# A change to a kernel

A Trainium2 kernel in raw Bass. Each change is traced through the code before it is run; then its result is given, and at the end why.

## The inputs

From the reference program:

~~~python
kernel_name = 'mk_flamingo_gated_d2_seqx_r4_4aa9a5'
~~~

The reference program's inputs, by name, type and shape:

~~~text
x: float32 [16, 256, 256]
ctx_768: float32 [16, 256, 192]
mask_BxS2_bk0: bool [16, 256]
g_xattn: float32 [2]
g_ffn: float32 [2]
L0_xattn_ln_x_g: float32 [192]
L0_xattn_ln_x_b: float32 [192]
L0_xattn_ln_l_g: float32 [256]
L0_xattn_ln_l_b: float32 [256]
L0_xattn_qn_g: float32 [64]
L0_xattn_kn_g: float32 [64]
L0_xattn_Wq: float32 [256, 256]
L0_xattn_Wkv: float32 [512, 192]
L0_xattn_Wlkv: float32 [512, 256]
L0_xattn_Wo: float32 [256, 256]
L0_xattn_bo: float32 [256]
L0_ffn_Wg: float32 [8, 256]
L0_ffn_W1: float32 [8, 352, 256]
L0_ffn_W2: float32 [8, 352, 256]
L0_ffn_W3: float32 [8, 256, 352]
L0_ffn_Ws1: float32 [352, 256]
L0_ffn_Ws2: float32 [352, 256]
L0_ffn_Ws3: float32 [256, 352]
L1_xattn_Wq: float32 [256, 256]
L1_xattn_bq: float32 [256]
L1_xattn_Wk: float32 [192, 256]
L1_xattn_bk: float32 [256]
L1_xattn_Wv: float32 [192, 256]
L1_xattn_bv: float32 [256]
L1_ffn_w_red: float32 [256, 16]
L1_ffn_wg: float32 [8, 16]
L1_ffn_W1: float32 [8, 256, 512]
L1_ffn_b1: float32 [8, 512]
L1_ffn_W2: float32 [8, 512, 256]
L1_ffn_b2: float32 [8, 256]
~~~

## The kernel

This version passes the check below. Parts that the changes do not touch are left out, as marked.

~~~python
import itertools
import numpy as np
import concourse.bass as bass
from concourse import mybir
from contextlib import ExitStack
F32 = mybir.dt.float32
F16 = mybir.dt.float16
I32 = mybir.dt.int32
U8 = mybir.dt.uint8
ALU = mybir.AluOpType
ACT = mybir.ActivationFunctionType
AX = mybir.AxisListType
ds = bass.ds
P = 128
B, S, C = 16, 256, 256
DC = 192
H, D = 4, 64
T = S // P
KC = C // P
# ... lines 20 to 111 left out
def phase_constants(nc, a, g):
    with ExitStack() as c:
# ... lines 114 to 116 left out
        with nc.Block() as block:
# ... lines 118 to 126 left out
            def _(v):
# ... lines 128 to 133 left out
                v.memset(g["headsel"][0:D, 0:1], 1.0)
                v.memset(g["padding"][:, NUMBER:NUMBER + 1], float(NTOK))
                v.memset(g["headsel"][D:P, 1:2], 1.0)
# ... lines 137 to 185 left out
class NextWeights:
# ... lines 187 to 199 left out
    def load(self, eng, i, q):
        if not isinstance(i, int) or i >= 4:
# ... lines 202 to 217 left out
def count(value):
    return max(value, 0) if isinstance(value, int) else value
def within(i, n):
    return not isinstance(i, int) or 0 <= i < n
# ... lines 222 to 230 left out
class Route:
    def __init__(self, nc, g, c, tag, K, SL, PR, RUN, rows, wg):
# ... lines 233 to 246 left out
        self.ex = sb("exps", [P, T, E + 1])
# ... lines 248 to 341 left out
    def act_exp(self, act, n):
        act.wait_ge(self.shifted_ready, n + 1)
        act.activation(self.ex[:], self.d[:], ACT.Exp).then_inc(self.exp_ready, 1)
# ... lines 345 to 443 left out
        self.after, self.part, self.more = take(self.routed, E1), take(self.routed, E1), take(E, NT)
        self.tiota, self.tf, self.jiota, self.jf = take(tiles, dt=I32), take(tiles), take(NT, dt=I32), take(NT)
        self.cnt, self.nt, self.before, self.base, self.steps = take(E), take(E), take(E1), take(E1), take(E1)
# ... lines 447 to 460 left out
        tf, jf, cnt, more, nt, before, base, steps = self.tf, self.jf, self.cnt, self.more, self.nt, self.before, self.base, self.steps
        after, part, row, ex = self.after, self.part, self.row, self.ex
# ... lines 463 to 495 left out
def phase_attn0(nc, a, g):
    NS1 = DC - P
    with ExitStack() as c:
        sb = lambda n, s, d=F32: c.enter_context(nc.sbuf_tensor(f"a0_{n}", s, d))
        pb = lambda n: c.enter_context(nc.psum_tensor(f"a0_{n}", [P, 512], F32))
# ... lines 501 to 503 left out
        PASSES = ((0, 0), (0, 1), (1, 0))
        CTX_PASSES = [(0, x, w) for x, w in PASSES] + [(1, 0, 0), (1, 0, 1)]
# ... lines 506 to 508 left out
        gains, gmax, gneg = sb("gain_rows", [P, 2, D]), sb("gain_bound", [P, 1]), sb("gain_products", [P, D])
        masku, maskf, bias = sb("mask_bytes", [P, B * T], U8), sb("mask_bias", [P, B, T]), sb("latent_bias", [P, 1])
# ... lines 511 to 516 left out
        qs, sq = sb("q_tokens", [P, T * H, D]), sb("q_squares", [P, T * H, D])
# ... lines 518 to 522 left out
        qTs = [halves(f"q_cols{p}", [P, 2, S]) for p in range(2)]
        kT = sb("k_cols", [P, 2, 2 * S])
        kTs = [halves(f"k_cols{p}", [P, 2, 2 * S]) for p in range(2)]
        va = [sb(f"v_ones{p}", [P, 4, H, D + 1]) for p in range(2)]
        pm = [sb(f"probs{i}", [P, 4, S]) for i in range(2)]
# ... lines 528 to 532 left out
        wl, wc = (x[:].rearrange("p j s -> p (j s)").rearrange("p (k c) -> p k c", k=KC) for x in pm)
        RB = [pb("front0"), pb("front1")]
        TA, TB = pb("tail_cols"), pb("tail_rows")
        SC = [pb("scores0"), pb("scores1")]
        O = [pb("out0"), pb("out1")]
        rt = Route(nc, g, c, "r0", 2, g["SL0"], g["PR0"], g["RUN0"], g["z0"], wg)
        weights, table, dummies_padded = Weights(nc, g, a, c), Table(nc, g, c, 0, [x[:].rearrange("p j s -> p (j s)") for x in (pm[0], pm[1], ksq)]), sem("dummies_padded")
# ... lines 540 to 546 left out
        scores, exps, pv = sem("scores"), sem("exps"), sem("pv")
        s2_on, s2_turned, s2_cols, s2_wo, s2_read = (sem(f"s2_{x}") for x in ("on", "turned", "cols", "wo", "read"))
        w_high, w_low, s1_high, s1_low, k_low, q_low, o_low = (sem(x) for x in ("w_high", "w_low", "s1_high", "s1_low", "k_low", "q_low", "o_low"))
        split = [(wq[:], [x[:] for x in wqs]), (wc[:, 0, :], [x[:, 0, :] for x in wcs]), (wc[0:NS1, 1, :], [x[0:NS1, 1, :] for x in wcs]),
# ... lines 551 to 553 left out
        loads = [(cols[:], a["cols0"]), (wq[:], a["wq0"].rearrange("(k p) f -> p k f", p=P)), (wo[:], a["wo0"].rearrange("(k p) f -> p k f", p=P)),
# ... lines 555 to 558 left out
                 (gains[:].rearrange("p k d -> p (k d)"), a["gains"].rearrange("(o n) -> o n", o=1).to_broadcast([P, 2 * D])),
                 (masku[:], a["mask"])]
        n_consts = 16 * len(loads)
        with nc.Block() as block:
            @block.sync
            def _(sp):
# ... lines 565 to 572 left out
                def step(n, q):
                    if within(n + 3, B):
                        load(n + 3, 1 - q)
                    if isinstance(n, int) and n == 2:
                        pad_dummies(sp, g, g["z0"], DUMMY0, dummies_padded)
                    if isinstance(n, int) and n == -3:
# ... lines 579 to 584 left out
                over_batches(sp, -3, step, B - 4)
                table.pad(sp, range(0, E, 2))
                table.finish(sp)
                rt.finish(sp, True)
                sp.wait_ge(dummies_padded, 16 * E)
            @block.gpsimd
            def _(pool):
                def rstd(m):
                    ch = Chain(pool, p1, m * P1)
                    pool.wait_ge(s1_stats, m + 1)
                    ch.link(pool.tensor_tensor(r1[:], mv[:, :, 1], g["epst"][:], ALU.add))
                    ch.link(pool.tensor_tensor(r1[:], r1[:], g["mhalf"][:, 0:4], ALU.pow))
                    ch.link(pool.tensor_tensor(r2[:], mv[:, 0:T, 1], r1[:, 0:T], ALU.mult))
                    ch.link(pool.tensor_tensor(r2[:], r2[:], r1[:, 0:T], ALU.mult))
                    ch.link(pool.tensor_tensor(r2[:], r2[:], g["epst"][:, 0:T], ALU.add))
                    ch.link(pool.tensor_tensor(r2[:], r2[:], g["mhalf"][:, 0:T], ALU.pow))
                    ch.link(pool.tensor_tensor(r1[:, 0:T], r1[:, 0:T], r2[:], ALU.mult))
                    pool.sem_inc(s1_rstd, 1)
                    assert ch.n == P1, ch.n
                def squares(m, i):
                    if i == 0:
                        pool.wait_ge(s1_ssk, count(m))
                    pool.wait_ge(freed_act, 3 * m + 2 + i)
                    pool.tensor_tensor(ksq[:, i, :], kT[:, i, :], kT[:, i, :], ALU.mult).then_inc(s1_ksq, 1)
                def q_scales(m):
                    pool.wait_ge(s1_qn, count(m))
                    pool.wait_ge(s1_ssq, m + 1)
                    pool.tensor_tensor(rq[:], ss[:, 0:8], g["mhalf"][:, 0:8], ALU.pow).then_inc(s1_rq, 1)
                def k_scales(m, p):
                    pool.wait_ge(exps, count(16 * (m - 1)))
                    pool.wait_ge(s1_ss, m + 1)
                    pool.tensor_tensor(rr[p][:], ss[:, 8:24], g["mhalf"][:, 0:16], ALU.pow).then_inc(s1_rr, 1)
                def step(n, q):
                    if within(n + 2, B):
                        rstd(n + 2)
                    if within(n + 1, B):
                        q_scales(n + 1)
                        squares(n + 1, 0)
                    if within(n - 1, B):
                        rt.pool_rstd(pool, n - 1)
                    if within(n + 1, B):
                        squares(n + 1, 1)
                        k_scales(n + 1, 1 - q)
                    if isinstance(n, int) and n == B + 1:
                        pool.wait_ge(pv, 8 * B)
                        table.pool_iotas(pool)
                    if within(n - 2, B):
                        rt.pool_scatter(pool, n - 2, q)
                    if within(n - 1, B):
                        rt.pool_z_low(pool, n - 1, 1 - q)
                over_batches(pool, -2, step)
            @block.scalar
            def _(act):
                act.wait_ge(consts_in, n_consts)
                for w, halved in split:
                    act.activation(halved[0], w, ACT.Copy, scale=WSCALE).then_inc(w_high, 1)
                act.activation(wcs[0][NS1:P, 1, :], wc[0:NS1, 1, :], ACT.Copy, scale=WSCALE).then_inc(w_high, 1)
                def front_lat_cols(m):
                    act.wait_ge(v_done, count(m))
                    act.wait_ge(s1_turned, 2 * m + 1)
                    for k in range(KC):
                        ins = act.activation(lT[:, k, :], RB[0][:, k * S:(k + 1) * S], ACT.Identity, bias=lnb[:, k:k + 1], scale=lng[:, k:k + 1])
                    ins.then_inc(s1_cols, 1)
                def front_ctx_cols(m):
                    act.wait_ge(s1_turned, 2 * m + 2)
                    for k, (o, w) in enumerate(CTX_CHUNKS):
                        ins = act.activation(cT[0:w, k, :], RB[1][0:w, k * S:(k + 1) * S], ACT.Identity, bias=cnb[0:w, k:k + 1], scale=cng[0:w, k:k + 1])
                    ins.then_inc(s1_cols, 1)
                def front_lat_high(m):
                    act.wait_ge(s1_cols, 2 * m + 1)
                    act.activation(lTs[0][:], lT[:], ACT.Copy).then_inc(s1_high, 1)
                def front_ctx_high(m):
                    act.wait_ge(s1_cols, 2 * m + 2)
                    for k, (o, w) in enumerate(CTX_CHUNKS):
                        ins = act.activation(cTs[0][0:w, k, :], cT[0:w, k, :], ACT.Copy)
                    ins.then_inc(s1_high, 1)
                def front_q_tokens(m):
                    act.wait_ge(s1_qn, count(m))
                    act.wait_ge(proj_ready, 4 * m + 1)
                    act.activation(qs[:].rearrange("p h d -> p (h d)"), RB[0][:], ACT.Copy, scale=1.0 / WSCALE).then_inc(freed_act, 1)
                def front_k(m, p, i):
                    if i == 0:
                        act.wait_ge(s1_ksq, count(2 * m))
                        act.wait_ge(scores, count(8 * (m - 1)))
                    act.wait_ge(proj_ready, 4 * m + 2 + i)
                    act.activation(kT[:, i, :], RB[1 - i][:], ACT.Copy, scale=1.0 / WSCALE)
                    act.activation(kTs[p][0][:, i, :], RB[1 - i][:], ACT.Copy, scale=1.0 / WSCALE).then_inc(freed_act, 1)
                def front_q(m, p):
                    act.wait_ge(s1_qturned, m + 1)
                    act.activation(qTs[p][0][:].rearrange("p k s -> p (k s)"), RB[1][:], ACT.Copy, scale=gqk[:, 0:1]).then_inc(s1_qT, 1)
                def exps_of(m, p, i):
                    pair, jt = divmod(i, 4)
                    act.wait_ge(pv, count(8 * m + i - 3))
                    act.wait_ge(scores, 8 * m + i + 1)
                    if i == 0:
                        act.wait_ge(s1_rr, m + 1)
                    act.sem_inc(g["carried_a"], 1)
# ... lines 682 to 688 stand in the diff
                    act.wait_ge(s2_turned, m + 1)
                    act.activation(onTs[0][:].rearrange("p k s -> p (k s)"), TA[:], ACT.Copy).then_inc(s2_cols, 1)
                def step(n, q):
                    core, front, tail = within(n, B), within(n + 1, B), within(n - 1, B)
                    if core:
                        exps_of(n, q, 0)
                    if front:
                        front_lat_high(n + 1)
                    if core:
                        exps_of(n, q, 1)
                    if tail:
                        tail_cols(n - 1)
                    if front:
                        front_ctx_cols(n + 1)
                    if core:
                        exps_of(n, q, 2)
                    if front:
                        front_ctx_high(n + 1)
                        front_q_tokens(n + 1)
                    if core:
                        exps_of(n, q, 3)
                    if within(n - 2, B):
                        rt.act_exp(act, n - 2)
                    if within(n + 1, weights.parts):
                        weights.high(act, n + 1, 1 - q)
                    if front:
                        front_k(n + 1, 1 - q, 0)
                    if core:
                        exps_of(n, q, 4)
                    if front:
                        front_k(n + 1, 1 - q, 1)
                    if core:
                        exps_of(n, q, 5)
                        exps_of(n, q, 6)
                    if tail:
                        rt.act_cols(act, n - 1, TA[:].rearrange("p (k s) -> p k s", k=KC))
                    if core:
                        exps_of(n, q, 7)
                    if tail:
                        rt.act_z_high(act, n - 1, 1 - q, True)
                    if isinstance(n, int) and n == -1:
                        act.wait_ge(consts_ready, 1)
                    if front:
                        front_q(n + 1, 1 - q)
                    if within(n + 2, B):
                        front_lat_cols(n + 2)
                over_batches(act, -2, step)
                table.pad(act, range(1, E, 2))
            @block.vector
            def _(v):
                def split_weights():
                    for i, (w, halved) in enumerate(split):
                        v.wait_ge(w_high, i + 1)
                        v.scalar_tensor_tensor(halved[1], w, WSCALE, halved[0], ALU.mult, ALU.subtract).then_inc(w_low, 1)
                def constants():
                    v.wait_ge(consts_in, n_consts)
                    ch = Chain(v, const_step)
                    ch.link(v.tensor_scalar(gate64[:], g["gate"][:, 0:1], 1.0 / WSCALE, None, ALU.mult))
                    ch.link(v.scalar_tensor_tensor(gqk[:], gqk[:], D ** -0.5, knraw[:], ALU.mult, ALU.mult))
                    ch.link(v.tensor_tensor(gneg[:], gains[:, 0, :], gains[:, 1, :], ALU.mult))
                    ch.link(v.tensor_reduce(gmax[:], gneg[:], AX.X, ALU.max, apply_absolute_value=True))
                    ch.link(v.tensor_scalar(bias[:], gmax[:], -(D ** 0.5), None, ALU.mult))
                    v.wait_ge(w_high, len(split) + 1)
                    v.memset(wcs[1][NS1:P, 1, :], 0.0).then_inc(w_low, 1)
                    ch.link(v.tensor_copy(maskf[:].rearrange("p b t -> p (b t)"), masku[:]))
                    ch.link(v.tensor_scalar(maskf[:], maskf[:], BIG, -BIG, ALU.mult, ALU.add))
                    ch.link(v.tensor_scalar(maskf[:], maskf[:], bias[:, 0:1], None, ALU.add))
                    ch.link(v.tensor_scalar(bo[:], bo[:], g["gate"][:, 0:1], None, ALU.mult))
                    for p in range(2):
                        ch.mark(v.memset(va[p][:, :, :, D:D + 1], 1.0))
                    ch.wait()
                    v.sem_inc(consts_ready, 3)
                chains = {}
                def pre_stats(m, p, i):
                    if i == 0:
                        chains["front"] = Chain(v, d0, m * D0)
                        v.wait_ge(landed[p], (m - p) * 16 + 32)
                        v.sem_inc(g["carried_v"], 1)
                    ch = chains["front"]
                    if i < 2:
                        ch.mark(v.bn_stats(st[:, 2 + i, :], cin[p][:, i, :]))
                    else:
                        ch.mark(v.bn_stats(st[:, i - 2, :], XRTile(g["XR"], m)[:, i - 2, :]))
                def pre_mean_var(m):
                    chains["front"].wait()
                    v.sem_inc(g["carried_v"], 1)
                    for t in range(4):
                        ins = v.bn_aggr(mv[:, t, :], st[:, t, :])
                    ins.then_inc(s1_stats, 1)
                def pre_norm(m, p, i):
                    if i == 0:
                        v.wait_ge(s1_turned, count(2 * m))
                        v.wait_ge(s1_rstd, m + 1)
                        v.sem_inc(g["carried_v"], 1)
                    if i < 2:
                        v.tensor_scalar(cn[:, i, :], cin[p][:, i, :], mv[:, 2 + i, 0:1], r1[:, 2 + i:3 + i], ALU.subtract, ALU.mult)
                    else:
                        ins = v.tensor_scalar(xn[:, i - 2, :], XRTile(g["XR"], m)[:, i - 2, :], mv[:, i - 2, 0:1], r1[:, i - 2:i - 1], ALU.subtract, ALU.mult)
                        if i == 3:
                            ins.then_inc(s1_norm, 1)
                def front_lat_low(m):
                    v.wait_ge(s1_high, 2 * m + 1)
                    v.tensor_tensor(lTs[1][:], lT[:], lTs[0][:], ALU.subtract).then_inc(s1_low, 1)
                def front_ctx_low(m):
                    v.wait_ge(s1_high, 2 * m + 2)
                    v.tensor_tensor(cTs[1][:, 0, :], cT[:, 0, :], cTs[0][:, 0, :], ALU.subtract)
                    v.tensor_tensor(cTs[0][NS1:P, 1, :], cT[0:NS1, 1, :], cTs[0][0:NS1, 1, :], ALU.subtract).then_inc(s1_low, 1)
                def front_k_low(m, p, i):
                    v.wait_ge(freed_act, 3 * m + 2 + i)
                    v.tensor_tensor(kTs[p][1][:, i, :], kT[:, i, :], kTs[p][0][:, i, :], ALU.subtract).then_inc(k_low, 1)
                def front_q_low(m, p):
                    v.wait_ge(s1_qT, m + 1)
                    v.scalar_tensor_tensor(qTs[p][1][:].rearrange("p k s -> p (k s)"), RB[1][:], gqk[:, 0:1],
                                           qTs[p][0][:].rearrange("p k s -> p (k s)"), ALU.mult, ALU.subtract).then_inc(q_low, 1)
                def tail_o_low(m):
                    v.wait_ge(s2_cols, m + 1)
                    v.tensor_tensor(onTs[1][:].rearrange("p k s -> p (k s)"), TA[:], onTs[0][:].rearrange("p k s -> p (k s)"), ALU.subtract).then_inc(o_low, 1)
                def front_squares(m, p):
# ... lines 807 to 811 left out
                    ch.mark(v.tensor_scalar(ss[:, 0:8], ss[:, 0:8], 1.0 / D, 1e-16, ALU.mult, ALU.max))
                    ch.wait()
                    v.sem_inc(s1_ssq, 1)
                def front_v(m, p, i):
                    v.tensor_scalar(va[p][:, 2 * i:2 * i + 2, :, 0:D].rearrange("p j h d -> p (j h) d"),
                                    RB[1 - i][:].rearrange("p (x d) -> p x d", d=D), 1.0 / WSCALE, None, ALU.mult).then_inc(freed_dve, 1)
                def front_sums(m):
                    ch = chains["front1"]
                    v.wait_ge(s1_rr, count(m))
                    ch.link(v.tensor_scalar(ss[:, 8:24], KSUM, 1.0 / D, 1e-16, ALU.mult, ALU.max))
                    v.sem_inc(s1_ss, 1)
                    assert ch.n == D1, ch.n
                def front_qn(m):
                    v.wait_ge(s1_qturned, count(m))
                    v.wait_ge(s1_rq, m + 1)
                    v.tensor_tensor(qn[:].rearrange("p t (h d) -> p (t h) d", d=D), qs[:], rq[:].unsqueeze(2).to_broadcast([P, 8, D]),
                                    ALU.mult).then_inc(s1_qn, 1)
                ov = [O[t][:, 0:H * (D + 1)].rearrange("p (h e) -> p h e", h=H) for t in range(T)]
                def tail_rsum(m):
                    ch = chains["tail"] = Chain(v, d2, m * D2)
                    v.wait_ge(pv, 8 * m + 8)
                    for t in range(T):
                        ch.mark(v.reciprocal(rs[:, t, :], ov[t][:, :, D]))
                def tail_on(m):
                    chains["tail"].wait()
                    v.wait_ge(s2_turned, count(m))
                    for t in range(T):
                        ins = v.tensor_tensor(on[:, t, :].rearrange("p (h d) -> p h d", h=H), ov[t][:, :, 0:D],
                                              rs[:, t, :].unsqueeze(2).to_broadcast([P, H, D]), ALU.mult)
# ... lines 841 to 850 left out
                def step(n, q):
                    front, tail = within(n + 1, B), within(n - 1, B)
                    m = n - 1
                    if isinstance(n, int) and n == -1:
                        split_weights()
                    def beside(i):
# ... lines 857 to 860 left out
                        elif front and i == 2:
# ... lines 862 to 868 left out
                        elif front and i == 9:
# ... lines 870 to 875 left out
                    if isinstance(n, int) and n == B + 1:
                        table.vector_numbers(v)
                    if isinstance(n, int) and n == -1:
                        constants()
                    if front:
# ... lines 881 to 883 left out
                    if front:
# ... lines 885 to 895 left out
                    if front:
                        front_k_low(n + 1, 1 - q, 1)
                        front_qn(n + 1)
                        v.wait_ge(pv, count(8 * n))
                        v.wait_ge(proj_ready, 4 * n + 8)
                        front_v(n + 1, 1 - q, 0)
                        v.wait_ge(s1_ssk, n + 2)
                        front_sums(n + 1)
                    if front:
                        v.wait_ge(v_done, n + 2)
                        front_v(n + 1, 1 - q, 1)
                    if within(n + 1, weights.parts):
                        weights.low(v, n + 1, 1 - q)
                    if front:
                        front_q_low(n + 1, 1 - q)
                over_batches(v, -2, step)
                table.vector_table(v)
            @block.tensor
            def _(pe):
                pe.wait_ge(consts_in, n_consts)
                ident = g["ident"]
                def turn_lat(m):
                    pe.wait_ge(s1_norm, m + 1)
                    pe.wait_ge(freed_dve, count(2 * m))
                    for k in range(KC):
                        for t in range(T):
                            ins = pe.transpose(RB[0][:, k * S + t * P:k * S + (t + 1) * P], xn[:, t, k * P:(k + 1) * P], ident[:])
                    ins.then_inc(s1_turned, 1)
                def turn_ctx(m):
                    pe.wait_ge(q_low, count(m))
                    for t in range(T):
                        for k, (o, w) in enumerate(CTX_CHUNKS):
                            ins = pe.transpose(RB[1][0:w, k * S + t * P:k * S + (t + 1) * P], cn[:, t, o:o + w], ident[:])
                    ins.then_inc(s1_turned, 1)
                def project_q(m):
                    pe.wait_ge(s1_low, 2 * m + 1)
                    for t in range(T):
                        for k in range(KC):
                            for x, w in PASSES:
                                ins = pe.matmul(RB[0][:, t * C:(t + 1) * C], lTs[x][:, k, t * P:(t + 1) * P], wqs[w][:, k, :],
                                                start=k + x + w == 0, stop=k == KC - 1 and x == 1)
                    ins.then_inc(proj_ready, 1)
                def project_k(m, i):
                    bank = RB[1 - i]
                    if i == 0:
                        pe.wait_ge(s1_low, 2 * m + 2)
                    else:
                        pe.wait_ge(freed_act, 3 * m + 1)
                    for k, x, w in CTX_PASSES:
                        pe.matmul(bank[:, 0:S], wcs[w][:, k, i * P:(i + 1) * P], cTs[x][:, k, :], start=k + x + w == 0, stop=k + w == 2)
                    for k in range(KC):
                        for x, w in PASSES:
                            ins = pe.matmul(bank[:, S:2 * S], wls[w][:, k, i * P:(i + 1) * P], lTs[x][:, k, :],
                                            start=k + x + w == 0, stop=k == KC - 1 and x == 1)
                    ins.then_inc(proj_ready, 1)
                def project_v_ctx(m):
                    pe.wait_ge(freed_act, 3 * m + 2)
                    for t in range(T):
                        for k, x, w in CTX_PASSES:
                            ins = pe.matmul(RB[1][:, t * C:(t + 1) * C], cTs[x][:, k, t * P:(t + 1) * P], wcs[w][:, k, C:2 * C],
                                            start=k + x + w == 0, stop=k + w == 2)
                    ins.then_inc(proj_ready, 1)
                def project_v_lat_key_sums(m):
                    pe.wait_ge(freed_act, 3 * m + 3)
                    for t in range(T):
                        for k in range(KC):
                            for x, w in PASSES:
                                ins = pe.matmul(RB[0][:, t * C:(t + 1) * C], lTs[x][:, k, t * P:(t + 1) * P], wls[w][:, k, C:2 * C],
                                                start=k + x + w == 0, stop=k == KC - 1 and x == 1)
                            if t + k == 2:
                                ins.then_inc(v_done, 1)
                            if t == 0 and k == 0:
                                pe.wait_ge(s1_ksq, 2 * m + 2)
                                pe.wait_ge(rt.prefix_read, count(m - 2))
                            jt = t * KC + k
                            for i in range(2):
                                ins = pe.matmul(KSUM[:, jt * 4 + i * 2:jt * 4 + i * 2 + 2], ksq[:, i, jt * P:(jt + 1) * P], g["headsel"][:], start=True, stop=True)
                    ins.then_inc(s1_ssk, 1)
                def turn_q(m):
                    pe.wait_ge(freed_dve, 2 * m + 1)
                    pe.wait_ge(s1_qn, m + 1)
                    for i in range(2):
                        for t in range(T):
                            ins = pe.transpose(RB[1][:, i * S + t * P:i * S + (t + 1) * P], qn[:, t, i * P:(i + 1) * P], ident[:])
# ... lines 980 to 993 stand in the diff
                    pair, jt = divmod(i, 4)
                    if i == 0:
                        pe.wait_ge(freed_dve, 2 * m + 2)
                        pe.wait_ge(s2_on, count(m))
                    pe.wait_ge(exps, 16 * m + 2 * i + 2)
                    for x in range(2):
                        h = 2 * pair + x
                        for t in range(T):
                            ins = pe.matmul(O[t][:, h * (D + 1):(h + 1) * (D + 1)], pm[x][:, jt, t * P:(t + 1) * P], va[p][:, jt, h, :],
                                            start=i + x == 0, stop=i + x == 8)
                    ins.then_inc(pv, 1)
                def turn_o(m):
                    pe.wait_ge(rt.cols_ready, count(m))
                    pe.wait_ge(s2_on, m + 1)
                    for k in range(KC):
                        for t in range(T):
                            ins = pe.transpose(TA[:, k * S + t * P:k * S + (t + 1) * P], on[:, t, k * P:(k + 1) * P], ident[:])
                    ins.then_inc(s2_turned, 1)
                def project_o(m):
                    pe.wait_ge(rt.logits_copied, count(m))
                    pe.wait_ge(o_low, m + 1)
                    for t in range(T):
                        for k in range(KC):
                            for x, w in PASSES:
                                ins = pe.matmul(TB[:, t * C:(t + 1) * C], onTs[x][:, k, t * P:(t + 1) * P], wos[w][:, k, :],
                                                start=k + x + w == 0, stop=k == KC - 1 and x == 1)
                    ins.then_inc(s2_wo, 1)
                def step(n, q):
                    core, front, tail = within(n, B), within(n + 1, B), within(n - 1, B)
                    m, f = n - 1, n + 1
                    if isinstance(n, int) and n == 0:
                        pe.wait_ge(consts_ready, 2)
                    if core:
                        score(n, q, 0)
                    if front:
                        turn_ctx(f)
                    if tail:
                        turn_o(m)
                    if core:
                        score(n, q, 1)
                        products(n, q, 0)
                    if isinstance(n, int) and n == -1:
                        pe.wait_ge(w_low, len(split) + 1)
                    if front:
                        project_q(f)
                    if core:
                        score(n, q, 2)
                        products(n, q, 1)
                    if tail:
                        project_o(m)
                    if core:
                        score(n, q, 3)
                        products(n, q, 2)
                    if front:
                        project_k(f, 0)
                    if core:
                        score(n, q, 4)
                        products(n, q, 3)
                    if front:
                        project_k(f, 1)
                    if core:
                        score(n, q, 5)
                    if tail:
                        pe.wait_ge(s2_read, m + 1)
                    if within(n - 2, B):
                        rt.pe_prefix(pe, n - 2, TB[:, 128:128 + (T + 1) * E].rearrange("p (t e) -> p t e", t=T + 1))
                    if core:
                        products(n, q, 4)
                    if front:
                        project_v_ctx(f)
                    if core:
                        score(n, q, 6)
                    if tail:
                        rt.pe_turn(pe, m, TA[:].rearrange("p (k s) -> p k s", k=KC))
                    if core:
                        products(n, q, 5)
                    if front:
                        project_v_lat_key_sums(f)
                    if core:
                        score(n, q, 7)
                    if front:
                        turn_q(f)
                    if core:
                        products(n, q, 6)
                    if front:
                        pe.wait_ge(s1_ss, f + 1)
                    if tail:
                        pe.wait_ge(rt.prefix_read, count(m))
                        rt.pe_logits(pe, m, TB[:, 0:T * E].rearrange("p (t e) -> p t e", t=T))
                    if core:
                        products(n, q, 7)
                    if within(n + 2, B):
                        turn_lat(n + 2)
                over_batches(pe, -2, step)
class XRTile:
    def __init__(self, xr, n):
        self.xr, self.n = xr, n
    def __getitem__(self, k):
        _, t, _ = k
        return self.xr[:, ds(self.n * T + t, 1), :].rearrange("p o c -> p (o c)")
def pad_dummies(sp, g, rows, dummy, done):
    for d in range(E):
        sp.dma_start(rows[dummy + d * P:dummy + (d + 1) * P, :], g["padding"][:, 0:rows.shape[1]]).then_inc(done, 16)
class TileExperts:
    def __init__(self, eng, name, table, n, top):
        self.eng, self.table, self.n, self.top = eng, table, n, top
        self.register = [eng.alloc_register(f"{name}{z}") for z in range(4)]
        self.looping, self.loaded = False, {}
    def at(self, i):
        return self.table[0:1, ds(i, 1)]
    def enter_loop(self, s):
        self.looping = True
        for i in (s - 2, s - 1, s):
            self.eng.reg_load(self.register[i % 4], self.at(i))
    def leave_loop(self):
        self.looping, self.loaded = False, {}
    def of(self, k):
        if self.looping:
            return bass.RuntimeValue.of_register_unchecked(self.register[(self.q + k) % 4]).with_bounds(min_val=0, max_val=self.top)
        i = self.s + k
        if i not in self.loaded:
            self.loaded[i] = self.eng.value_load(self.at(i), min_val=0, max_val=self.top)
        return self.loaded[i]
    def ahead(self):
        if self.looping:
            self.eng.reg_load(self.register[(self.q + 1) % 4], self.at(self.s + 1))
        elif within(self.s + 1, self.n):
            self.of(1)
def over_tiles(eng, step, n, experts=None, next_weights=None):
    def run(s, q, filling):
        if experts:
            experts.s, experts.q = s, q
        step(s, q, filling)
    if next_weights:
        first, end = next_weights.FIRST, next_weights.FIRST + next_weights.PIECES
        loops = [(first, end - 4, True), (end, end + (n - 3 - end) // 4 * 4, False)]
    else:
        loops = [(8, 8 + (n - 3 - 8) // 4 * 4, False)]
    at = -3
    for first, end, filling in loops:
        for s in range(at, first):
            run(s, s % 4, True)
        if experts:
            experts.enter_loop(first)
        with eng.Fori(first, end - 3, 4) as s:
            for q in range(4):
                run(s + q, q, filling)
        if experts:
            experts.leave_loop()
        at = end
    for s in range(at, n + 3):
        run(s, s % 4, True)
def phase_experts(nc, a, g, layer, out=None):
    if layer == 0:
        tiles, F, zd, yd, EW = TILES0, F0, g["z0"], g["y0"], E + 1
        wh, wl, uh, ul, NF = g["w13h"], g["w13l"], g["w2h"], g["w2l"], 2
        chunks = F0_CHUNKS
    else:
        tiles, F, zd, yd, EW = ROUTED1, F1, g["z1"], None, E
        wh, wl, uh, ul, NF = g["v1h"], g["v1l"], g["v2h"], g["v2l"], 1
        chunks = [(k * P, P) for k in range(F1 // P)]
    NCH = len(chunks)
    HW = NCH * P
    rows = zd.shape[0]
    with ExitStack() as c:
        sb = lambda n, s, d=F32: c.enter_context(nc.sbuf_tensor(f"e{layer}_{n}", s, d))
        pb = lambda n: c.enter_context(nc.psum_tensor(f"e{layer}_{n}", [P, 512], F32))
# ... lines 1161 to 1188 left out
        with nc.Block() as block:
# ... lines 1190 to 1288 left out
            def _(v):
# ... lines 1290 to 1303 left out
                def step(s, q, filling):
                    if layer == 0 and isinstance(s, int) and s == tiles:
# ... lines 1306 to 1342 left out
def phase_attn1(nc, a, g):
    with ExitStack() as c:
        sb = lambda n, s, d=F32: c.enter_context(nc.sbuf_tensor(f"a1_{n}", s, d))
        pb = lambda n: c.enter_context(nc.psum_tensor(f"a1_{n}", [P, 512], F32))
# ... lines 1347 to 1367 left out
        pm, pT = sb("probs", [P, T, S]), sb("prob_cols", [P, T, S])
        BT, BC = pb("turn"), pb("turn_ctx")
        PJ, WB = pb("proj"), pb("joint")
        SC, PT, O, R = pb("scores"), pb("prob_turn"), pb("out"), pb("route")
# ... lines 1372 to 1390 left out
        with nc.Block() as block:
            @block.sync
            def _(sp):
# ... lines 1394 to 1399 left out
                def step(n, q):
                    if within(n + 4, B):
                        load_y(n + 4, q)
                    if isinstance(n, int) and n == -4:
                        for dst, src in loads:
                            sp.dma_start(dst, src).then_inc(consts_in, 16)
                    if isinstance(n, int) and n == 2:
                        pad_dummies(sp, g, g["z1"], DUMMY1, dummies_padded)
                    if isinstance(n, int) and n == 0:
# ... lines 1409 to 1419 left out
            def _(pool):
# ... lines 1421 to 1434 left out
                def step(n, q):
# ... lines 1436 to 1439 left out
                    if isinstance(n, int) and n == -2:
# ... lines 1441 to 1444 left out
                    if isinstance(n, int) and n == B + 1:
# ... lines 1446 to 1452 left out
            def _(act):
# ... lines 1454 to 1469 left out
                def bias_q(m, p):
                    act.wait_ge(scored, count(m - 1))
                    act.wait_ge(proj_ready, 2 * m + 1)
                    for k, (o, w) in enumerate(D_CHUNKS):
                        ins = act.activation(qT[p][0:w, k, :], PJ[0:w, k * S:(k + 1) * S], ACT.Identity, bias=bqk[0:w, k:k + 1])
# ... lines 1475 to 1479 left out
                def exps(n):
                    act.wait_ge(p_turned, count(n))
                    act.wait_ge(maxed, n + 1)
                    for t in range(T):
                        ins = act.activation(pm[:, t, :], SC[:, t * S:(t + 1) * S], ACT.Exp, bias=nmax[:, t:t + 1], accum_out=esum[:, t:t + 1])
# ... lines 1485 to 1489 left out
                def step(n, q):
                    core, front, tail = within(n, B), within(n + 1, B), within(n - 1, B)
                    if isinstance(n, int) and n == -1:
                        joint_weights()
                    if front:
                        columns(n + 1, 1 - q)
                    if core:
                        exps(n)
                    if front:
                        bias_q(n + 1, 1 - q)
                    if core:
# ... lines 1501 to 1507 left out
                    if front:
# ... lines 1509 to 1512 left out
            def _(v):
# ... lines 1514 to 1540 left out
                def x2_step(m, p, i):
# ... lines 1542 to 1546 left out
                    ch, (k, t) = chains["x2"], divmod(i, T)
# ... lines 1548 to 1572 left out
                def maxima(n):
                    v.wait_ge(expd, count(n))
                    v.wait_ge(scored, n + 1)
                    v.tensor_reduce(nmax[:], SC[:].rearrange("p (t s) -> p t s", t=T), AX.X, ALU.max, negate=True).then_inc(maxed, 1)
# ... lines 1577 to 1591 left out
                def step(n, q):
                    core, front, tail = within(n, B), within(n + 1, B), within(n - 1, B)
# ... lines 1594 to 1596 left out
                    if core:
# ... lines 1598 to 1608 left out
                    if core:
                        scales(n)
                    if isinstance(n, int) and n == B + 1:
# ... lines 1612 to 1616 left out
                    if core:
                        x3(n)
                    if isinstance(n, int) and n == -3:
                        chains["router"] = router_norms()
                    if isinstance(n, int) and n == -2:
# ... lines 1622 to 1625 left out
            def _(pe):
# ... lines 1627 to 1657 left out
                def project_q(m):
                    pe.wait_ge(s1_cols, m + 1)
                    pe.wait_ge(freed_act, count(m))
                    for i, (o, w) in enumerate(D_CHUNKS):
                        for k in range(KC):
                            ins = pe.matmul(PJ[0:w, i * S:(i + 1) * S], wqk[:, k, o:o + w], lT[:, k, :], start=k == 0, stop=k == KC - 1)
                    ins.then_inc(proj_ready, 1)
# ... lines 1665 to 1669 left out
                def score(n, p):
                    pe.wait_ge(freed_act, n + 1)
                    pe.wait_ge(expd, count(n))
                    for t in range(T):
                        for k, (o, w) in enumerate(D_CHUNKS):
                            ins = pe.matmul(SC[:, t * S:(t + 1) * S], qT[p][0:w, k, t * P:(t + 1) * P], cT[p][0:w, k, :], start=k == 0, stop=k == KC - 1)
                    ins.then_inc(scored, 1)
                def turn_probs(n):
                    pe.wait_ge(rt.cols_ready, count(n - 1))
                    pe.wait_ge(expd, n + 1)
                    for j in range(T):
                        for t in range(T):
                            ins = pe.transpose(PT[:, j * S + t * P:j * S + (t + 1) * P], pm[:, t, j * P:(j + 1) * P], ident[:])
# ... lines 1683 to 1690 left out
                def step(n, q):
                    core, front, tail = within(n, B), within(n + 1, B), within(n - 1, B)
                    m = n - 1
                    if isinstance(n, int) and n == -1:
                        join_weights()
                    if front:
                        turn(n + 1, 1 - q)
                    if isinstance(n, int) and n == -1:
                        router()
                        pe.wait_ge(joint_ready, 2)
                    if core:
                        score(n, q)
# ... lines 1703 to 1705 left out
                    if front:
                        project_q(n + 1)
                    if core:
                        turn_probs(n)
                    if front:
# ... lines 1711 to 1713 left out
                    if tail:
                        pe.wait_ge(p_cols, count(min(n + 1, B) if isinstance(n, int) else n + 1))
                        rt.pe_turn(pe, m, PT[:].rearrange("p (k s) -> p k s", k=KC))
                    if core:
# ... lines 1718 to 1755 left out
~~~

## The check

Each version is built for the chip and then run in the instruction-level simulator with its race detector on. The run must end, and the outputs must be finite and agree with the reference within bounds. A version can fail by a data race, a semaphore race, a deadlock, NaN or inf, wrong values, a read of memory that it has not written, or a refusal by the build. The simulator fills memory that was never written with NaN and refuses most reads of bytes that still belong to an earlier tile.

## Change 1, to the kernel above

~~~diff
--- before.py
+++ after.py
@@ -682,7 +682,7 @@
                     for x in range(2):
                         h = 2 * pair + x
                         b = maskf[:, ds(m, 1), jt] if jt < 2 else bias[:, 0:1]
-                        act.activation(pm[x][:, jt, :], SC[x][:, 0:S], ACT.Exp, bias=b,
+                        act.activation(pm[x][:, jt, :], SC[x][:, i % 2 * S:(i % 2 + 1) * S], ACT.Exp, bias=b,
                                        scale=rr[p][:, jt * 4 + h:jt * 4 + h + 1]).then_inc(exps, 1)
                 def tail_cols(m):
                     act.wait_ge(s2_wo, count(m))
@@ -980,14 +980,14 @@
                     ins.then_inc(s1_qturned, 1)
                 def score(m, p, i):
                     pair, jt = divmod(i, 4)
-                    pe.wait_ge(exps, count(16 * m + 2 * i))
+                    pe.wait_ge(exps, count(16 * m + 2 * (i - 1)))
                     if i == 0:
                         pe.wait_ge(q_low, m + 1)
                         pe.wait_ge(k_low, 2 * m + 2)
                     for x, w in PASSES:
                         for half in range(2):
                             lo = half * D
-                            ins = pe.matmul(SC[half][:, 0:S], kTs[p][w][lo:lo + D, pair, jt * P:(jt + 1) * P],
+                            ins = pe.matmul(SC[half][:, i % 2 * S:(i % 2 + 1) * S], kTs[p][w][lo:lo + D, pair, jt * P:(jt + 1) * P],
                                             qTs[p][x][lo:lo + D, pair, :], start=x + w == 0, stop=x == 1)
                     ins.then_inc(scores, 1)
                 def products(m, p, i):
~~~

### Trace

1. The diff, hunk by hunk.
 - Hunk 1 (`exps_of`, ScalarE): the Exp input moves from `SC[x][:, 0:S]` to `SC[x][:, i % 2 * S:(i % 2 + 1) * S]`. It touches `SC[0]`, `SC[1]`, and still writes `pm[x]` and increments `exps`.
 - Hunk 2a (`score`, TensorE): the wait falls from `count(16 * m + 2 * i)` to `count(16 * m + 2 * (i - 1))`.
 - Hunk 2b (`score`): the matmul output moves to the same alternating half of `SC[half]`. `scores` is incremented as before.

2. Shapes. `pb` makes `[P, 512]` F32, which is 2048 bytes per partition, exactly one bank. S = 256, so even i uses columns 0:256 and odd i uses 256:512. `i % 2 * S` parses as `(i % 2) * S`, and i is a Python integer at every call (0 to 7), so no symbolic modulo arises. Each output stays inside one bank, and writer and reader choose the same half. No bounds problem.

3. Can a later `start` damage the finished scores in the other half? `start=x + w == 0` opens a group in score(1) while columns 0:256 hold score(0). The Trainium skill's PSUM page states that the first matmul's flag clears bits over the whole bank and quadrants, not data. score(0) has already stopped accumulating, since its three passes precede score(1) on the queue. The values survive. The two halves of one score go to `SC[0]` and `SC[1]`, so row tiles 0:64 and 64:128 still write separate banks.

4. Is a half overwritten before its reader finishes? For m=0, i=2 the wait is exps >= 2, which means both Exps of i=0 completed, and i=0 used the same half. For i=7 the wait is 12, covering i=5. For m=1, i=0 the wait is 14, covering i=6 of m=0, the same half. Byte for byte, the wait covers the reuse.

5. Does it cover the bank? Take m=0. score(0) waits `count(-2)` = 0 and increments `scores` to 1. ScalarE passes `act.wait_ge(scores, 8 * m + i + 1)` = 1 and starts reading `SC[0][:, 0:256]`, then `SC[1][:, 0:256]`. score(1) now waits exps >= 0, which is no wait. It writes `SC[0][:, 256:512]` and `SC[1][:, 256:512]` on all 128 partitions. TensorE writes and ScalarE reads the same bank and quadrants with no order from this wait.

6. Could something between the two scores on TensorE supply the order? At n=0 the queue is score(0), `turn_ctx(1)`, score(1). `turn_ctx` waits `q_low` >= 1, already needed by score(0). There is no tail at n=0. Neither involves `exps`. In a middle trip `turn_o(m)` is added, waiting `rt.cols_ready` >= n-1 and `s2_on` >= n. `s2_on` concerns `on`, built by `tail_on` after `pv` of the previous batch. Its increment line is left out, but no printed line ties it to this batch's Exp. Nothing printed closes the pair.

7. A second place, m=0, i=2. Before it come `products(0)` with exps >= 2, and `project_q(1)` with s1_low >= 3. The latter leads back through `front_lat_low` to `front_lat_high(1)`, which ScalarE issues before `exps_of(n, q, 1)`. So Exp(1) can still be reading columns 256:512 when score(2) writes 0:256. With score(3), `products(1)` proves exps >= 4 only, while Exp(2) needs 6. Adjacent scores 5 and 6 give the same kind of gap: `products(4)` proves 10, while Exp(5) needs 12. The exposure recurs in every batch.

8. The batch seam: score(m, 0) waits 16m-2, yet `products(m-1, 7)` earlier on the queue waits 16(m-1)+16 = 16m. That edge is ordered, bank included.

9. Other users of the weakened wait. `front_k` guards `kTs[p]` by scores >= 8(m-1), and `pm` reuse is guarded in `exps_of` by pv >= 8m+i-3. `products` still waits 16m+2i+2. The semaphores still increment by one in order, so no wait becomes ambiguous. No cycle appears, because a wait was only lowered.

10. Weighing. Values and addresses hold up, and no deadlock or refusal shows. The fault is a bank shared by a TensorE write and a ScalarE read with no ordering, first at batch 0 between Exp(0) and score(1). The skill's PSUM page calls disjoint columns of one bank and quadrant a collision and says to guard by bank × quadrant rather than by address. score(1) follows only a few transposes after score(0), so real overlap is likely as well. The forecast is a PSUM bank conflict reported as a race.

Verdict before the run: it fails with a data race (chance of passing: 7 in 100).

### Result

The version failed with a data race.

~~~text
PsumBankConflict: PSUM bank conflict (core 0): Activation READ(a0_scores0) and the earlier PE WRITE(a0_scores0) both use PSUM bank 4, partitions 0-31, and nothing orders them: the earlier instruction is PE instruction #95 and engine Activation is only synchronized with PE instructions through #86.
Prior Instruction I-3493 :  PE Matmult out=[dt.float32@a0_scores0_set+256:[[512, 128], [1, 256]]] in=[dt.float16@a0_q_cols0_low_set:[[512, 64], [1, 256]], dt.float16@a0_k_cols0_high_set+128:[[1024, 64], [1, 128]]] start_tensor_calc=False stop_tensor_calc=True tile_size=(64, 128) tile_position=(0, 0) 
Current Instruction I-966 : ACT Activation out=[dt.float32@a0_probs0_set:[[1024, 128], [1, 256]]] in=[dt.float32@a0_scores0_set:[[512, 128], [1, 256]], dt.float32@a0_mask_bias_set:[[32, 128], [2, 1]], dt.float32@a0_k_scales0_set:[[16, 128], [1, 1]], 0] func=ActivationFunctionType.Exp  update:S[a0_exps]++1
~~~

## Why change 1 failed

Another version passed the same check. Against the failing version (the hunks that bear on the fault; 3 others are left out):

~~~diff
--- before.py
+++ after.py
@@ -675,14 +675,14 @@
                 def exps_of(m, p, i):
                     pair, jt = divmod(i, 4)
                     act.wait_ge(pv, count(8 * m + i - 3))
-                    act.wait_ge(scores, 8 * m + i + 1)
+                    act.wait_ge(scores, 4 * m + i // 2 + 1)
                     if i == 0:
                         act.wait_ge(s1_rr, m + 1)
                     act.sem_inc(g["carried_a"], 1)
                     for x in range(2):
                         h = 2 * pair + x
                         b = maskf[:, ds(m, 1), jt] if jt < 2 else bias[:, 0:1]
-                        act.activation(pm[x][:, jt, :], SC[x][:, i % 2 * S:(i % 2 + 1) * S], ACT.Exp, bias=b,
+                        act.activation(pm[x][:, jt, :], SC[x][:, jt % 2 * S:(jt % 2 + 1) * S], ACT.Exp, bias=b,
                                        scale=rr[p][:, jt * 4 + h:jt * 4 + h + 1]).then_inc(exps, 1)
                 def tail_cols(m):
                     act.wait_ge(s2_wo, count(m))
@@ -979,16 +979,18 @@
                             ins = pe.transpose(RB[1][:, i * S + t * P:i * S + (t + 1) * P], qn[:, t, i * P:(i + 1) * P], ident[:])
                     ins.then_inc(s1_qturned, 1)
                 def score(m, p, i):
-                    pair, jt = divmod(i, 4)
-                    pe.wait_ge(exps, count(16 * m + 2 * (i - 1)))
+                    pair, both = divmod(i, 2)
+                    pe.wait_ge(exps, count(16 * m + 4 * i))
                     if i == 0:
                         pe.wait_ge(q_low, m + 1)
                         pe.wait_ge(k_low, 2 * m + 2)
-                    for x, w in PASSES:
-                        for half in range(2):
-                            lo = half * D
-                            ins = pe.matmul(SC[half][:, i % 2 * S:(i % 2 + 1) * S], kTs[p][w][lo:lo + D, pair, jt * P:(jt + 1) * P],
-                                            qTs[p][x][lo:lo + D, pair, :], start=x + w == 0, stop=x == 1)
+                    for t in range(2):
+                        jt = 2 * both + t
+                        for x, w in PASSES:
+                            for half in range(2):
+                                lo = half * D
+                                ins = pe.matmul(SC[half][:, t * S:(t + 1) * S], kTs[p][w][lo:lo + D, pair, jt * P:(jt + 1) * P],
+                                                qTs[p][x][lo:lo + D, pair, :], start=x + w == 0, stop=x == 1)
                     ins.then_inc(scores, 1)
                 def products(m, p, i):
                     pair, jt = divmod(i, 4)
@@ -1029,49 +1031,39 @@
                         turn_ctx(f)
                     if tail:
                         turn_o(m)
+                    if isinstance(n, int) and n == -1:
+                        pe.wait_ge(w_low, len(split) + 1)
+                    if front:
+                        project_q(f)
                     if core:
                         score(n, q, 1)
                         products(n, q, 0)
-                    if isinstance(n, int) and n == -1:
-                        pe.wait_ge(w_low, len(split) + 1)
-                    if front:
-                        project_q(f)
-                    if core:
-                        score(n, q, 2)
                         products(n, q, 1)
                     if tail:
                         project_o(m)
-                    if core:
-                        score(n, q, 3)
+                    if front:
+                        project_k(f, 0)
+                    if core:
+                        score(n, q, 2)
                         products(n, q, 2)
-                    if front:
-                        project_k(f, 0)
-                    if core:
-                        score(n, q, 4)
                         products(n, q, 3)
                     if front:
                         project_k(f, 1)
-                    if core:
-                        score(n, q, 5)
                     if tail:
                         pe.wait_ge(s2_read, m + 1)
                     if within(n - 2, B):
                         rt.pe_prefix(pe, n - 2, TB[:, 128:128 + (T + 1) * E].rearrange("p (t e) -> p t e", t=T + 1))
-                    if core:
+                    if front:
+                        project_v_ctx(f)
+                    if core:
+                        score(n, q, 3)
                         products(n, q, 4)
-                    if front:
-                        project_v_ctx(f)
-                    if core:
-                        score(n, q, 6)
                     if tail:
                         rt.pe_turn(pe, m, TA[:].rearrange("p (k s) -> p k s", k=KC))
                     if core:
                         products(n, q, 5)
                     if front:
                         project_v_lat_key_sums(f)
-                    if core:
-                        score(n, q, 7)
-                    if front:
                         turn_q(f)
                     if core:
                         products(n, q, 6)
~~~

The PE instruction writes `a0_scores0_set+256` from the `+128` columns of `a0_k_cols0_high_set` with the low query half. That is the last pass of `score(0, p, 1)` into `SC[0]`. The Activation reads columns 0:256 of the same tensor and writes `a0_probs0_set` at offset 0, so it is the first Exp of `exps_of(0, p, 0)`.

`count(16 * m + 2 * (i - 1))` gives 0 for i=1, so `score` 1 waits for no Exp. Exp 0 needs only `scores` >= 1, which `score` 0 supplies. Both may then use the one bank that `pb` allots. The message confirms it: Activation is synchronized with PE only through #86, and the write is #95. Before the change the wait was `16 * m + 2 * i`, 2 here, which covered both Exps of i=0.

The repair fills both halves in one `score` call, makes the Exp wait for `4 * m + i // 2 + 1`, and makes the next `score` wait for `16 * m + 4 * i`, the four Exps of the previous pair of blocks. The bank therefore has one user at a time: a cure.

The rule comes from the skill's PSUM page: a TensorE write and a ScalarE read of one bank × quadrant collide even at disjoint columns. When they overlap on a chip, the error is raised and reads mostly return wrong data, so a chip would be harmed too.

The trace in hindsight. The forecast was right. Step 5 decided it and named the very pair of the message: Exp(0) on columns 0:256 against score(1) on 256:512, with a wait on 0. Step 4 had found the reuse of a half safe, and step 5 rightly asked about the bank.

Step 6 left `s2_on` partly open because its increment is not printed. The message settles the batch 0 case, where no tail runs. The further gaps of step 7 (scores 2, 3 and 6) are not run. The passing version does not have them, since each `score` there waits for all Exps of the previous pair.

To carry over. When a PSUM double buffer is made from two halves of one bank and the writer's wait is lowered by one step, check order per bank × quadrant between the engines, not per column range.
